# A change to a kernel

A Trainium2 kernel in raw Bass for eight cores. Each change is traced through the code before it is run; then its result is given, and at the end why.

## The inputs

From the reference program:

~~~python
kernel_name = 'mk_seq_preln_d1_jaxref_4096_63f434'
def setup_inputs(seed: int = 0):
    np.random.seed(seed)
    _w = jnp.asarray
    def _L0_attn_setup():
        import jax, jax.numpy as jnp
        import numpy as np
        HIDDEN = 4096
        NHQ = 32
        NHKV = 8
        HEAD_DIM = HIDDEN // NHQ
        THETA = 10000.0
        def _rope(x, theta_base):
            b, h, s, d = x.shape
            inv_freq = 1.0 / theta_base ** (jnp.arange(0, d, 2, dtype=jnp.float32)[:d // 2] / d)
            freqs = jnp.arange(s, dtype=jnp.float32)[:, None] * inv_freq[None, :]
            cos = jnp.cos(freqs).astype(x.dtype)
            sin = jnp.sin(freqs).astype(x.dtype)
            x1, x2 = (x[..., :d // 2], x[..., d // 2:])
            return jnp.concatenate([x1 * cos - x2 * sin, x2 * cos + x1 * sin], axis=-1)
        key = jax.random.key(seed)
        ks = jax.random.split(key, 5)
        std = 1.0 / np.sqrt(HIDDEN)
        x = jax.random.normal(ks[0], (2, 2048, HIDDEN), dtype=jnp.float32)
        Wq = jax.random.normal(ks[1], (HIDDEN, HIDDEN), dtype=jnp.float32) * std
        Wk = jax.random.normal(ks[2], (HIDDEN, NHKV * HEAD_DIM), dtype=jnp.float32) * std
        Wv = jax.random.normal(ks[3], (HIDDEN, NHKV * HEAD_DIM), dtype=jnp.float32) * std
        Wo = jax.random.normal(ks[4], (HIDDEN, HIDDEN), dtype=jnp.float32) * std
        return {'x': x, 'Wq': Wq, 'Wk': Wk, 'Wv': Wv, 'Wo': Wo}
    _L0_attn_in = _L0_attn_setup()
    def _L0_ffn_setup():
        import jax, jax.numpy as jnp
        import numpy as np
        LORA_R = 16
        SCALE = 16.0 / np.sqrt(16.0)
        NUM_EXPERTS = 4
        TOP_K = 2
        IN_F = 4096
        OUT_F = 4096
        key = jax.random.key(seed)
        k_x, k_a, k_b, k_r = jax.random.split(key, 4)
        x = jax.random.normal(k_x, (2, 2048, IN_F), dtype=jnp.float32)
        A = jax.random.normal(k_a, (NUM_EXPERTS, LORA_R, IN_F), dtype=jnp.float32) * (1.0 / np.sqrt(IN_F))
        B = jax.random.normal(k_b, (NUM_EXPERTS, OUT_F, LORA_R), dtype=jnp.float32) * 0.02
        Wr = jax.random.normal(k_r, (NUM_EXPERTS, IN_F), dtype=jnp.float32) * 0.02
        return {'x': x, 'A': A, 'B': B, 'Wr': Wr}
    _L0_ffn_in = _L0_ffn_setup()
    _d = {
        "L0_attn_x": _L0_attn_in["x"],
        "L0_attn_Wq": _L0_attn_in["Wq"],
        "L0_attn_Wk": _L0_attn_in["Wk"],
        "L0_attn_Wv": _L0_attn_in["Wv"],
        "L0_attn_Wo": _L0_attn_in["Wo"],
        "L0_ffn_A": _L0_ffn_in["A"],
        "L0_ffn_B": _L0_ffn_in["B"],
        "L0_ffn_Wr": _L0_ffn_in["Wr"],
    }
    _x0 = _d["L0_attn_x"]
    _d["L0_attn_x"] = jax.random.normal(jax.random.fold_in(jax.random.key(seed), 1), (8, 2048, 4096), dtype=_x0.dtype)
    del _x0
    return _d
~~~

## The kernel

This version passes the check below. Parts that the changes do not touch are left out, as marked.

~~~python
import numpy as np
import ml_dtypes
import concourse.bass as bass
import concourse.mybir as mybir
from concourse.bass_utils import run_bass_kernel_spmd
BFNP = ml_dtypes.bfloat16
F32 = mybir.dt.float32
F32R = mybir.dt.float32r
BF16 = mybir.dt.bfloat16
AX = mybir.AxisListType.X
OP = mybir.AluOpType
AF = mybir.ActivationFunctionType
NEG_SHIFT = -16.0
EPS = 1e-5
D = 4096
S = 2048
NCH = D // 128
NKV = 8
NG = 4
NT = S // 128
NE = 4
R = 16
ER = NE * R
EW = ER + NE + 1
SCL = float(1.0 / np.sqrt(128.0))
GQ = (1, 2, 3, 0)
TILES = tuple(4 * g + jl for g in range(NG) for jl in (3, 2, 1, 0))
STEPS = [(tp, j, i) for tp, j in enumerate(TILES) for i in range(j + 1)]
NSTEP = len(STEPS)
ENDS = [sum(j + 1 for j in TILES[:tp + 1]) - 1 for tp in range(NT)]
ONES_AT = {ENDS[tp] + 3: tp for tp in range(NT)}
OUT_AT = {ENDS[tp] + 5: tp for tp in range(NT)}
NTICK = NSTEP + 5
def stage_units(k):
    q = [(k, "Q", h, g) for h in range(4) for g in GQ]
    if k == 0:
        return [(k, c, 0, g) for g in range(NG) for c in "KV"] + q
    return q + [(k, c, 0, g) for c in "KV" for g in range(NG)]
UNITS = [u for k in range(NKV) for u in stage_units(k)]
NU = len(UNITS)
UNIT_NO = {u: n for n, u in enumerate(UNITS)}
ROPED = [u for u in UNITS if u[1] != "V"]
ROPE_NO = {u: n for n, u in enumerate(ROPED)}
HEADS = []
for u in UNITS:
    if u[:3] not in HEADS:
        HEADS.append(u[:3])
HEAD_NO = {hd: n for n, hd in enumerate(HEADS)}
FIRST_UNIT = {hd: min(n for n, u in enumerate(UNITS) if u[:3] == hd) for hd in HEADS}
FINAL_UNIT = {hd: max(n for n, u in enumerate(UNITS) if u[:3] == hd) for hd in HEADS}
NBLK = 4 * len(HEADS)
def ropes_ready(k, g):
    need = [(k, "K", 0, gg) for gg in range(g + 1)] + [(k, "Q", h, g) for h in range(4)]
    return max(ROPE_NO[u] for u in need) + 1
def adds_of(tp):
    return max(1, TILES[tp])
ADDS_THROUGH = [sum(adds_of(t) for t in range(tp + 1)) for tp in range(NT)]
ADDS_STAGE = ADDS_THROUGH[-1]
def adds_at(step):
    k, s = divmod(step, NSTEP)
    tp, j, i = STEPS[s]
    before = ADDS_THROUGH[tp] - adds_of(tp)
    return k * ADDS_STAGE + before + max(1, i)
def blk_slot(b):
    return b if b < 8 else (b - 8) % 7
def blk_fill(b):
    return sum(1 for x in range(b + 1) if blk_slot(x) == blk_slot(b))
def unit_ticks(n):
    k, pos = divmod(n, 24)
    if n < 24 or (n < NU and pos >= 16):
        return 0, 0, 0
    if n < NU:
        return k - 1, NTICK * pos // 16, NTICK * (pos + 1) // 16
    u = n - NU
    first = 0 if u == 0 else min(NTICK, 16 + 5 * (u - 1))
    return 7, first, min(NTICK, 16 + 5 * u)
def by_dve(n):
    return 2 + n % 2
def evacs_dve(n):
    return sum(by_dve(m) for m in range(n))
def evacs_act(n):
    return 4 * n - evacs_dve(n)
NH = 39
NW = 3
NOUT = 8
NPU = NG * 32
def deltas_in(u):
    g, j = divmod(u, 32)
    if g == 0 or j < 2 or j > 10:
        return range(0)
    a = 0 if j == 2 else 2 + 4 * (j - 3)
    return range((g - 1) * 32 + a, (g - 1) * 32 + min(32, 2 + 4 * (j - 2)))
def build_program():
    nc = bass.Bass("TRN2", target_bir_lowering=False)
    x_d = nc.dram_tensor("x", [S, D], F32, kind="ExternalInput").ap()
    xt_d = nc.dram_tensor("xt", [NG, 32, 128, 512], F32, kind="ExternalInput").ap()
    wqkv_d = nc.dram_tensor("wqkv", [NKV, 6, 128, D], F32, kind="ExternalInput").ap()
    wo_d = nc.dram_tensor("wo", [32, 128, D], F32, kind="ExternalInput").ap()
    awr_d = nc.dram_tensor("awr", [128, NCH * EW], F32, kind="ExternalInput").ap()
    bcat_d = nc.dram_tensor("bcat", [128, D // 2], F32, kind="ExternalInput").ap()
    cost_d = nc.dram_tensor("cost", [128, S], F32, kind="ExternalInput").ap()
    sint_d = nc.dram_tensor("sint", [128, S], F32, kind="ExternalInput").ap()
    iden_d = nc.dram_tensor("iden", [128, 128], BF16, kind="ExternalInput").ap()
    idenf_d = nc.dram_tensor("idenf", [EW, EW], F32, kind="ExternalInput").ap()
    tri_d = nc.dram_tensor("tri", [128, 128], BF16, kind="ExternalInput").ap()
    out_d = nc.dram_tensor("out", [NG, 32, 128, 512], F32, kind="ExternalOutput").ap()
    wos_d = nc.dram_tensor("wos", [32, 128, D], BF16, kind="Internal").ap()
    ao_d = nc.dram_tensor("aod", [NG, 128, 28 * 512], BF16, kind="Internal").ap()
    backing_h = nc.sbuf_tensor("backing", [128, 212800], mybir.dt.uint8).__enter__()
    base_addr = nc.lookup_mloc(backing_h).addr
    def at(name, cols, dtype, off):
        size = 2 if dtype == BF16 else 4
        assert off + cols * size <= 212800 and off % 4 == 0
        return nc.alloc_sbuf_tensor_at(name, [128, cols], dtype, offset=base_addr + off)
    XQ = 131072
    EO = XQ + 28672
    KO = EO + 4096
    TO = KO + 8192
    WR = TO + 16384
    ES = WR + 14336
    RC = ES + 4096
    TT = RC + 2048
    CO = TT + 2048
    xnT = at("xnT", NG * NCH * 512, BF16, 0)
    qslot = {(0, 0): at("q_0", 2048, BF16, XQ)}
    qslot[(1, 0)] = qslot[(0, 0)]
    for par in range(2):
        for g in range(1, NG):
            qslot[(par, g)] = at(f"q{par}_{g}", 2048, BF16, XQ + 4096 * (1 + 3 * par + g - 1))
    stage_off = [XQ, XQ + 16384, 3 * 32768, 3 * 32768 + 16384]
    xs = [at(f"xs{i}", D, F32, o) for i, o in enumerate(stage_off)]
    xsn = [at(f"xsn{i}", D if i < 3 else 2 * D, BF16, o) for i, o in enumerate(stage_off)]
    ering = [at(f"e{i}", 512, BF16, EO + 1024 * i) for i in range(4)]
    kt = at("kt", S, BF16, KO)
    vt = at("vt", S, BF16, KO + 4096)
    cost = at("cost_sb", S, F32, TO)
    sint = at("sint_sb", S, F32, TO + 8192)
    wblk = [at(f"wb{i}", 1024, BF16, WR + 2048 * i if i < 7 else ES) for i in range(8)]
    esum = [at(f"esum{i}", 512, F32R, ES + 2048 * i) for i in range(3)]
    esumf = [t[:, :].bitcast(F32) for t in esum]
    rcp = [at(f"rcp{i}", 512, F32, ES + 2048 * i) for i in range(3)]
    tb = [at(f"t{i}", 512, BF16, TT + 1024 * i) for i in range(2)]
    onesf = at("onesf", 128, F32, TT)
    iden = at("iden_sb", 128, BF16, CO)
    tri = at("tri_sb", 128, BF16, CO + 256)
    onesr = at("onesr", 128, F32R, CO + 512)
    onesb = at("onesb", 128, BF16, CO + 1024)
    bst = at("bst", 48, F32, CO + 1280)
# ... lines 149 to 157 left out
    h_off = ([28672, 30720] + [32768 + 2048 * i for i in range(16)]
             + [65536 + 8192 + 2048 * i for i in range(12)]
             + [3 * 32768 + 28672, 3 * 32768 + 30720] + [WR + 2048 * i for i in range(7)])
    h_free = ([UNIT_NO[(7, "V", 0, 0)]] * 2 + [UNIT_NO[(7, "V", 0, 1)]] * 16
              + [UNIT_NO[(7, "V", 0, 2)]] * 12 + [NU - 1] * 9)
    h = [at(f"h{i}", 512, F32, o) for i, o in enumerate(h_off)]
    wob = [at(f"wo{i}", D, BF16, o) for i, o in enumerate([TO, TO + 8192, 65536])]
    AQ = XQ + 4096
# ... lines 166 to 171 left out
    idenf = at("idenf_sb", EW, F32, AQ + 4416 + 7168 + 288)
    bcat = at("bcat_sb", D // 2, BF16, EO)
    midsb = at("midsb", 512, F32, KO)
    gcm = at("gcm", 272, F32, KO + 2048)
# ... lines 176 to 179 left out
    bank = [nc.psum_tensor(f"bank{i}", [128, 512], F32).__enter__()[:, :] for i in range(8)]
    pbank, sbank, obank = bank[0:2], bank[2:4], bank[4:6]
    nbank, mbank = bank[6], bank[7]
    def obank_no(t):
        return (4, 5, 7)[t % NT % 3] if t < 7 * NT else 4 + t % 2
    def obank_of(t):
        return bank[obank_no(t)]
    def obank_before(t):
        return max([x for x in range(max(0, t - NT), t) if obank_no(x) == obank_no(t)], default=-1)
    lnbank = [b.bitcast(BF16) for b in bank[2:6]]
    mbank_bf = mbank.bitcast(BF16)
    dbank = bank[2:6]
    def sem(name):
        return nc.semaphore(name).__enter__()
# ... lines 194 to 196 left out
    s_awr, s_bcat = sem("awr_in"), sem("bcat_in")
    s_x = [sem(f"x{i}_in") for i in range(4)]
    s_w = [sem(f"w{i}_in") for i in range(8)]
    s_conv = [sem(f"wo_kept{i}") for i in range(4)]
# ... lines 201 to 208 left out
    s_prj, s_blk = sem("unit_done"), sem("block_used")
    s_rr, s_rope = sem("rope_products"), sem("rope_done")
    s_vT, s_vtp, s_ve = sem("vT_evac"), sem("v_transposed"), sem("v_evac")
    s_sc, s_ex, s_tri_v, s_pv, s_es = (sem("scores_done"), sem("exp_done"), sem("tri_done"),
                                       sem("pv_done"), sem("rowsum_add"))
    s_n, s_ln, s_rcp, s_ao = sem("rowsum_bcast"), sem("rowsum_ln"), sem("rowsum_rcp"), sem("ao_done")
# ... lines 215 to 221 left out
    s_dl, s_la = sem("delta_mm"), sem("delta_add")
    def qhead(k, g, hh, p0=0, p1=128):
        return qslot[(k % 2, g)][p0:p1, hh * 512:(hh + 1) * 512]
    def qtile(k, g, jl):
        return qslot[(k % 2, g)][:, :].rearrange("p (h t) -> p h t", t=512)[
            :, :, jl * 128:(jl + 1) * 128]
    def heads4(ap):
        return ap.rearrange("p (h q) -> p h q", q=128)
    def xchunk(g, ci):
        if g == NG - 1:
            return xnT[:, g * NCH * 512:(g + 1) * NCH * 512].rearrange(
                "p (j c) -> p j c", j=4)[:, :, ci * 128:(ci + 1) * 128]
        return heads4(xnT[:, (g * NCH + ci) * 512:(g * NCH + ci + 1) * 512])
    def xnT_place(n, q):
        g, jl = divmod(n, 4)
        if g == NG - 1:
            c0 = g * NCH * 512 + jl * D + q * 1024
            return heads4(xnT[:, c0:c0 + 1024])
        return xnT[:, (g * NCH + q * 8) * 512:(g * NCH + q * 8 + 8) * 512].rearrange(
            "p (a t) -> p a t", t=512)[:, :, jl * 128:(jl + 1) * 128]
    def x_fill(n):
        return (n % 4, n // 4 + 1) if n < 12 else ((0, 4), (1, 4), (3, 4), (0, 5))[n - 12]
    def xs_half(n, half):
        if n == 14:
            return xsn[3][:, (4096 if half else 6144) + 0:(6144 if half else 8192)]
        return xsn[x_fill(n)[0]][:, half * 2048:(half + 1) * 2048]
    GATE_OPS = 18
    def tensor_program(e):
        def tile_transposes(n, q):
            src = xs_half(n, q // 2)
            e.wait_ge(s_xn, 2 * n + 2 if n == 14 else 2 * n + q // 2 + 1)
            if n and q < by_dve(n - 1):
                e.wait_ge(s_evd, evacs_dve(n - 1) + q + 1)
            elif n:
                e.wait_ge(s_eva, evacs_act(n - 1) + q - by_dve(n - 1) + 1)
            for c in range(8):
                m = nc.tensor.transpose(lnbank[q][:, c * 128:(c + 1) * 128],
                                        src[:, (q % 2 * 8 + c) * 128:(q % 2 * 8 + c + 1) * 128],
                                        iden[:, :])
            m.then_inc(s_tp, 1)
        def score(step):
            k, s = divmod(step, NSTEP)
            tp, j, i = STEPS[s]
            g, jl = divmod(j, 4)
            if tp % 4 == 0 and i == 0:
                e.wait_ge(s_rope, ropes_ready(k, g))
            if step >= 2:
                e.wait_ge(s_ex, step - 1)
            nc.tensor.matmul(heads4(sbank[step % 2]), kt[:, i * 128:(i + 1) * 128],
                             qtile(k, g, jl), start=True, stop=True).then_inc(s_sc, 1)
        def values(step):
            k, s = divmod(step, NSTEP)
            tp, j, i = STEPS[s]
            t = k * NT + tp
            if i == 0 and obank_before(t) >= 0:
                e.wait_ge(s_ao, obank_before(t) + 1)
            if i == 0 and tp == 2 and t < 7 * NT:
                e.wait_ge(s_ve, 4 * k + 4)
            if i == 0 and tp % 4 == 0:
                e.wait_ge(s_ve, k * 4 + j // 4 + 1)
            e.wait_ge(s_ex, step + 1)
            if i == j:
                e.wait_ge(s_tri_v, t + 1)
            nc.tensor.matmul(obank_of(t), vt[:, i * 128:(i + 1) * 128], ering[step % 4][:, :],
                             start=(i == 0), stop=(i == j)).then_inc(s_pv, 1)
        def row_sums(t):
            k, tp = divmod(t, NT)
            e.wait_ge(s_es, k * ADDS_STAGE + ADDS_THROUGH[tp])
            if t:
                e.wait_ge(s_ln, t)
            nc.tensor.matmul(nbank, onesr[:, :], esum[t % 3][:, :],
                             start=True, stop=True).then_inc(s_n, 1)
        def tick(k, s):
            if s < NSTEP:
                score(k * NSTEP + s)
            if s in ONES_AT:
                row_sums(k * NT + ONES_AT[s])
            if 2 <= s < NSTEP + 2:
                values(k * NSTEP + s - 2)
        def v_transposes(n):
            k, c, hh, g = UNITS[n]
            nv = k * 4 + g
            e.wait_ge(s_vT, nv + 1)
            if nv:
                e.wait_ge(s_ve, nv)
            if k and c == "V" and g == 0:
                e.wait_ge(s_ao, k * NT)
            for a in range(4):
                m = nc.tensor.transpose(mbank_bf[:, a * 128:(a + 1) * 128],
                                        tb[nv % 2][:, a * 128:(a + 1) * 128], iden[:, :])
            m.then_inc(s_vtp, 1)
        def tick_slots(n, span):
            k, a, b = unit_ticks(n)
            at_mm = {}
            for x in range(a, b):
                at_mm.setdefault((2 * (x - a) + 1) * span // (2 * (b - a)), []).append(x)
            return k, at_mm
        def bank_free(n):
            if n < 2:
                return
            u = UNITS[n - 2]
            if u[1] == "V":
                e.wait_ge(s_vT, u[0] * 4 + u[3] + 1)
            else:
                e.wait_ge(s_rr, 3 * (ROPE_NO[u] + 1))
        def delta_pair(d):
            g, j = divmod(d, 32)
# ... lines 329 to 334 left out
            block = slice((j // 2) * 128, (j // 2 + 1) * 128)
            nc.tensor.matmul(dbank[d % 4], bcat[0:64, block], gmidT[0:64, :],
                             start=True, stop=True).then_inc(s_dl, 1)
            nc.tensor.matmul(dbank[d % 4 + 1], bcat[64:128, block], gmidT[64:128, :],
                             start=True, stop=True).then_inc(s_dl, 1)
        def mid_product(u):
            g, j = divmod(u, 32)
            e.wait_ge(s_d, u + 1)
            if u == 0:
                e.wait_ge(s_awr, 16)
            nc.tensor.matmul(mbank[0:EW, :], awr[:, j * EW:(j + 1) * EW], dring[u % 3][:, :],
                             start=(j == 0), stop=(j == 31)).then_inc(s_mid, 1)
        def shift_product(g):
            e.wait_ge(s_hb, g + 1)
            if g == 0:
                e.wait_ge(s_ve, 4 * NKV)
            else:
                e.wait_ge(s_me, g)
            nc.tensor.matmul(mbank, onesb[:, :], dring[(g * 32) % 3][:, :],
                             start=True, stop=True).then_inc(s_shm, 1)
        def column_sums():
            e.wait_ge(s_ln, NKV * NT)
            for ci in range(NCH):
                m = nc.tensor.matmul(nbank[:, 0:EW], onesb[:, :], awr[:, ci * EW:(ci + 1) * EW],
                                     start=(ci == 0), stop=(ci == NCH - 1))
            m.then_inc(s_cs, 1)
        def token_stats(g):
# ... lines 362 to 368 left out
            for t in range(4):
                nc.tensor.transpose(nbank[:, t * EW:(t + 1) * EW],
                                    midsb[0:EW, t * 128:(t + 1) * 128], idenf[0:EW, 0:EW])
            for t in range(4):
                m = nc.tensor.matmul(nbank[:, 4 * EW + t:4 * EW + t + 1],
                                     ssq[:, t * 128:(t + 1) * 128], onec[:, 0:1],
                                     start=True, stop=True)
            m.then_inc(s_st, 1)
        def gmid_transposes(g):
            e.wait_ge(s_gv, GATE_OPS * (g + 1))
            if g == 0:
                e.wait_ge(s_ex, NKV * NSTEP)
            else:
                e.wait_ge(s_la, g * 32)
            for p0 in (0, 64):
                for t in range(4):
                    m = nc.tensor.matmul(dbank[3][p0:p0 + 64, t * 128:(t + 1) * 128],
                                         gmid[:, t * 64:(t + 1) * 64], iden[:, :],
                                         start=True, stop=True)
            m.then_inc(s_gt, 1)
# ... lines 389 to 392 left out
        for n, (k, c, hh, g) in enumerate(UNITS):
# ... lines 394 to 400 left out
            for ci in range(NCH):
# ... lines 402 to 407 left out
                if ci == NCH - 1:
                    m.then_inc(s_prj, 1)
                elif final and ci % 8 == 7:
                    m.then_inc(s_blk, 1)
                for s in at_mm.get(ci, ()):
                    tick(ka, s)
# ... lines 414 to 417 left out
        for u in range(NPU):
# ... lines 419 to 428 left out
            for ci in range(NCH):
                if j == 0 and ci == 28:
                    e.wait_ge(s_ao, 7 * NT + 4 * (g + 1))
                src = aoT[g % 2][:, ci * 512:(ci + 1) * 512] if ci < 28 else qhead(7, g, ci - 28)
                m = nc.tensor.matmul(pbank[u % 2], wob[u % NW][:, ci * 128:(ci + 1) * 128], src,
# ... lines 434 to 461 left out
    def scalar_program(e):
        def normalise(n, between):
            p = n % 2
            b = x_fill(n)[0]
            e.wait_ge(s_ag, n + 1)
            nc.scalar.activation(lnv[p], agg[p][:, 1:2], AF.Ln,
                                 bias=cvals[:, 0:1]).then_inc(s_ln1, 1)
            e.wait_ge(s_ln1, 2 * n + 1)
            nc.scalar.activation(rstd[p], lnv[p], AF.Exp,
                                 scale=cvals[:, 1:2]).then_inc(s_ln1, 1)
            e.wait_ge(s_ln1, 2 * n + 2)
# ... lines 473 to 482 left out
        def evac_xnT(n):
            for q in range(by_dve(n), 4):
                e.wait_ge(s_tp, 4 * n + q + 1)
                nc.scalar.activation(xnT_place(n, q), heads4(lnbank[q]), AF.Identity).then_inc(s_eva, 1)
        def evac_vT(n):
            k, c, hh, g = UNITS[n]
            nv = k * 4 + g
            e.wait_ge(s_prj, n + 1)
            if k == 0:
                e.wait_ge(s_rope, ROPE_NO[(0, "K", 0, g)] + 1)
            else:
                e.wait_ge(s_rope, ROPE_NO[(k, "K", 0, NG - 1)] + 1)
            if nv >= 2:
                e.wait_ge(s_vtp, nv - 1)
            nc.scalar.activation(tb[nv % 2][:, :], pbank[n % 2], AF.Identity).then_inc(s_vT, 1)
        def evac_v(n):
            k, c, hh, g = UNITS[n]
            nv = k * 4 + g
            e.wait_ge(s_vtp, nv + 1)
            if k:
                e.wait_ge(s_pv, k * NSTEP)
            nc.scalar.activation(vt[:, g * 512:(g + 1) * 512], mbank_bf[:, 0:512],
                                 AF.Identity).then_inc(s_ve, 1)
        def exponentials(step):
            e.wait_ge(s_sc, step + 1)
            if step >= 4:
                e.wait_ge(s_pv, step - 3)
                e.wait_ge(s_es, adds_at(step - 4))
            nc.scalar.activation(ering[step % 4][:, :], sbank[step % 2], AF.Exp,
                                 bias=cvals[:, 3:4], scale=cvals[:, 2:3]).then_inc(s_ex, 1)
        def inverse_sums(t):
            e.wait_ge(s_n, t + 1)
            nc.scalar.activation(rcp[t % 3][:, :], nbank, AF.Ln).then_inc(s_ln, 1)
            e.wait_ge(s_ln, t + 1)
            nc.scalar.activation(rcp[t % 3][:, :], rcp[t % 3][:, :], AF.Exp, scale=-1.0).then_inc(s_rcp, 1)
        def tick(k, s):
            if s < NSTEP:
                exponentials(k * NSTEP + s)
            if s in ONES_AT:
                inverse_sums(k * NT + ONES_AT[s])
        def square(u):
            g, j = divmod(u, 32)
            e.wait_ge(s_d, u + 1)
            if j == 0:
# ... lines 527 to 535 left out
        def evac_mid(g):
            e.wait_ge(s_mid, 32 * (g + 1))
            if g:
                e.wait_ge(s_st, g)
            nc.scalar.activation(midsb[0:EW, :], mbank[0:EW, :], AF.Identity).then_inc(s_me, 1)
        def gate_rows(g):
            e.wait_ge(s_gv, GATE_OPS * g + 4)
            nc.scalar.activation(gsm[:, 16:20], gsm[:, 12:16], AF.Ln,
                                 bias=cvals[:, 0:1]).then_inc(s_gr, 1)
            e.wait_ge(s_gr, 2 * g + 1)
            nc.scalar.activation(gsm[:, 20:24], gsm[:, 16:20], AF.Exp,
                                 scale=cvals[:, 1:2]).then_inc(s_gr, 1)
            e.wait_ge(s_gv, GATE_OPS * g + 13)
            nc.scalar.activation(gsm[:, 64:80], gsm[:, 48:64], AF.Exp).then_inc(s_gx, 1)
        def evac_gmidT(g):
            e.wait_ge(s_gt, g + 1)
            if g:
                e.wait_ge(s_dl, 32 * g)
            nc.scalar.activation(gmidT[:, :], dbank[3], AF.Identity).then_inc(s_gte, 1)
        e.wait_ge(s_cv, 8)
        nc.scalar.activation(small[:, 17:18], onec, AF.Ln)
        for n in range(NT):
            def between(n=n):
                if n:
                    evac_xnT(n - 1)
            normalise(n, between)
            if n in (8, 12):
                evac_vT(UNIT_NO[(0, "V", 0, (n - 8) // 4)])
            if n in (9, 13):
                evac_v(UNIT_NO[(0, "V", 0, (n - 9) // 4)])
        evac_xnT(NT - 1)
        evac_vT(UNIT_NO[(0, "V", 0, 2)])
        evac_v(UNIT_NO[(0, "V", 0, 2)])
        evac_vT(UNIT_NO[(0, "V", 0, 3)])
        for n in range(8, NU):
            k, a, b = unit_ticks(n)
            half = (a + b) // 2
            for s in range(a, half):
                tick(k, s)
            if UNITS[n - 1][1] == "V":
                evac_v(n - 1)
            for s in range(half, b):
                tick(k, s)
            if UNITS[n][1] == "V":
                evac_vT(n)
        for u in range(NPU):
# ... lines 582 to 604 left out
    def vector_program(e):
        def stats(n):
            p = n % 2
            b, fill = x_fill(n)
            if n:
                e.wait_ge(s_x[b], 16 * fill)
                e.wait_ge(s_ag, n)
            else:
                e.wait_ge(s_xh, 16)
            for su in range(8):
                if n == 0 and su == 4:
                    e.wait_ge(s_x[b], 16)
                nc.vector.bn_stats(bst[:, 6 * su:6 * (su + 1)],
                                   xs[b][:, 512 * su:512 * (su + 1)]).then_inc(s_bn, 1)
            e.wait_ge(s_bn, 8 * (n + 1))
            if n >= 2:
                e.wait_ge(s_rs, n - 1)
            nc.vector.bn_aggr(agg[p], bst[:, :]).then_inc(s_ag, 1)
            e.wait_ge(s_ag, n + 1)
            nc.vector.tensor_scalar(nmean[p], agg[p][:, 0:1], -1.0, 0.0,
                                    OP.mult, OP.add).then_inc(s_nm, 1)
        def evac_xnT(n, q):
            e.wait_ge(s_tp, 4 * n + q + 1)
            nc.vector.tensor_copy(xnT_place(n, q), heads4(lnbank[q])).then_inc(s_evd, 1)
        def rope(n):
            k, c, hh, g = UNITS[n]
            no = ROPE_NO[UNITS[n]]
            p = pbank[n % 2]
            c0 = g * 512
            e.wait_ge(s_prj, n + 1)
            if k == 0 and c == "K":
                e.wait_ge(s_cos[g], 16)
                e.wait_ge(s_sin[g], 16)
            if no:
                e.wait_ge(s_rope, no)
            if k == 0 and c == "K" and g:
                e.wait_ge(s_vtp, g)
            elif (k == 0 and hh == 0 and g == GQ[0]) or (k and c == "Q" and hh == 0 and g == GQ[0]):
                e.wait_ge(s_vtp, 4 * k if k else 4)
            nc.vector.tensor_tensor(tb[0][:, :], p, cost[:, c0:c0 + 512], OP.mult).then_inc(s_rr, 1)
            nc.vector.tensor_tensor(tb[1][0:64, :], p[64:128, :], sint[64:128, c0:c0 + 512],
                                    OP.mult).then_inc(s_rr, 1)
            nc.vector.tensor_tensor(tb[1][64:128, :], p[0:64, :], sint[0:64, c0:c0 + 512],
                                    OP.mult).then_inc(s_rr, 1)
            if c == "K":
                dst = kt[:, c0:c0 + 512]
                if k:
                    e.wait_ge(s_sc, k * NSTEP)
            else:
                dst = qhead(k, g, hh)
                if g == 0 and k:
                    e.wait_ge(s_aod[0], 16 * k)
                elif g and k >= 2:
                    e.wait_ge(s_aod[g], 16 * (k - 1))
            e.wait_ge(s_rr, 3 * (no + 1))
            nc.vector.tensor_tensor(dst, tb[0][:, :], tb[1][:, :], OP.add).then_inc(s_rope, 1)
        def accumulate(step):
            k, s = divmod(step, NSTEP)
            tp, j, i = STEPS[s]
            t = k * NT + tp
            er = ering[step % 4]
            e.wait_ge(s_ex, step + 1)
            if i == j:
                nc.vector.tensor_tensor(heads4(er[:, :]), heads4(er[:, :]),
                                        tri[:, :].unsqueeze(1).broadcast_to([128, 4, 128]),
                                        OP.mult).then_inc(s_tri_v, 1)
                e.wait_ge(s_tri_v, t + 1)
            if i == 0 and j:
                return
            if i <= 1 and t >= 3:
                e.wait_ge(s_ao, t - 2)
            if i == 0:
                nc.vector.tensor_copy(esum[t % 3][:, :], er[:, :]).then_inc(s_es, 1)
            elif i == 1:
                nc.vector.tensor_tensor(esum[t % 3][:, :], ering[(step - 1) % 4][:, :], er[:, :],
                                        OP.add).then_inc(s_es, 1)
            else:
                e.wait_ge(s_es, adds_at(step) - 1)
                nc.vector.tensor_tensor(esum[t % 3][:, :], esumf[t % 3], er[:, :],
                                        OP.add).then_inc(s_es, 1)
        def attention_out(t):
            k, tp = divmod(t, NT)
            g, jl = divmod(TILES[tp], 4)
            e.wait_ge(s_rcp, t + 1)
            e.wait_ge(s_pv, k * NSTEP + ENDS[tp] + 1)
            nc.vector.tensor_tensor(qtile(k, g, jl), heads4(obank_of(t)), heads4(rcp[t % 3][:, :]),
                                    OP.mult).then_inc(s_ao, 1)
        def tick(k, s):
            if s in OUT_AT:
                attention_out(k * NT + OUT_AT[s])
            if s < NSTEP:
                accumulate(k * NSTEP + s)
        def residual(u):
            hs = h[u % NH]
            e.wait_ge(s_xl[u % NOUT], 16 * (u // NOUT + 1))
            e.wait_ge(s_wo, u + 1)
            nc.vector.tensor_tensor(hs[:, :], pbank[u % 2], hs[:, :], OP.add).then_inc(s_h, 1)
        def cast_first(g):
            u = g * 32
            e.wait_ge(s_h, u + 1)
            if u >= 3:
                e.wait_ge(s_mid, u - 2)
                e.wait_ge(s_sq, u - 2)
            else:
                e.wait_ge(s_aod[1], 16 * 7)
                e.wait_ge(s_aod[2], 16 * 7)
                e.wait_ge(s_aod[3], 16 * 7)
            nc.vector.tensor_copy(dring[u % 3][:, :], h[u % NH][:, :]).then_inc(s_hb, 1)
        def shift_copy(g):
            e.wait_ge(s_shm, g + 1)
            nc.vector.tensor_copy(shift[:, :], mbank).then_inc(s_sh, 1)
            e.wait_ge(s_sh, g + 1)
        def centre(u):
            e.wait_ge(s_h, u + 1)
            if u >= 3:
                e.wait_ge(s_mid, u - 2)
                e.wait_ge(s_sq, u - 2)
            elif u:
                e.wait_ge(s_vtp, 4 * NKV)
            nc.vector.tensor_tensor(dring[u % 3][:, :], h[u % NH][:, :], shift[:, :],
                                    OP.subtract).then_inc(s_d, 1)
        def gates(g):
# ... lines 727 to 733 left out
            def row(c):
                return gsm[:, c:c + 4]
            def row3(c, shape):
                return row(c).unsqueeze(2).broadcast_to(shape)
            def grid(c):
                return gsm[:, c:c + 16].rearrange("p (t v) -> p t v", v=NE)
# ... lines 740 to 742 left out
            nc.vector.tensor_scalar(row(0).unsqueeze(2), mt[:, :, EW - 1:EW], 1.0 / D, 0.0,
                                    OP.mult, OP.add).then_inc(s_gv, 1)
            nc.vector.tensor_scalar(row(4), nbank[:, 4 * EW:4 * EW + 4], 1.0 / D, 0.0,
                                    OP.mult, OP.add).then_inc(s_gv, 1)
            e.wait_ge(s_gv, n0 + 2)
            nc.vector.tensor_tensor(row(8), row(0), row(0), OP.mult).then_inc(s_gv, 1)
            e.wait_ge(s_gv, n0 + 3)
            nc.vector.tensor_tensor(row(12), row(4), row(8), OP.subtract).then_inc(s_gv, 1)
            nc.vector.tensor_tensor(tm, csum[:, 0:EW - 1].unsqueeze(1).broadcast_to(sums),
                                    row3(0, sums), OP.mult).then_inc(s_gv, 1)
            e.wait_ge(s_gv, n0 + 5)
            nc.vector.tensor_tensor(cm, mt[:, :, 0:EW - 1], tm, OP.subtract).then_inc(s_gv, 1)
            e.wait_ge(s_gv, n0 + 6)
            e.wait_ge(s_gr, 2 * g + 2)
            nc.vector.tensor_tensor(cm, cm, row3(20, sums), OP.mult).then_inc(s_gv, 1)
            e.wait_ge(s_gv, n0 + 7)
            nc.vector.tensor_reduce(row(24), lg, AX, OP.max).then_inc(s_gv, 1)
# ... lines 760 to 762 left out
            nc.vector.scalar_tensor_tensor(grid(32), grid(32), -1e30, lg,
                                           OP.mult, OP.add).then_inc(s_gv, 1)
            e.wait_ge(s_gv, n0 + 10)
            nc.vector.tensor_reduce(row(28), grid(32), AX, OP.max).then_inc(s_gv, 1)
# ... lines 767 to 770 left out
            e.wait_ge(s_gx, g + 1)
            nc.vector.tensor_tensor(grid(96), grid(64), grid(80), OP.mult).then_inc(s_gv, 1)
            e.wait_ge(s_gv, n0 + 14)
            nc.vector.tensor_reduce(row(112), grid(96), AX, OP.add).then_inc(s_gv, 1)
# ... lines 775 to 777 left out
            nc.vector.scalar_tensor_tensor(grid(96), grid(96), 4.0, row3(116, four),
                                           OP.mult, OP.mult).then_inc(s_gv, 1)
            e.wait_ge(s_gv, n0 + 17)
            if g:
                e.wait_ge(s_gt, g)
            nc.vector.tensor_tensor(
                gmid[:, :].rearrange("p (t a r) -> p t a r", t=4, a=NE),
                cm[:, :, 0:ER].rearrange("p t (a r) -> p t a r", r=R),
                grid(96).unsqueeze(3).broadcast_to([128, 4, NE, R]), OP.mult).then_inc(s_gv, 1)
        def add_delta(d):
            hs = h[d % NH]
            e.wait_ge(s_dl, d + 1)
            nc.vector.tensor_tensor(hs[:, :], dbank[d % 4], hs[:, :], OP.add).then_inc(s_la, 1)
        nc.vector.memset(onesf[:, :], 1.0).then_inc(s_cv, 1)
        nc.vector.memset(onesb[:, :], 1.0 / 128.0).then_inc(s_cv, 1)
        nc.vector.memset(onec[:, :], 1.0).then_inc(s_cv, 1)
        nc.vector.memset(cvals[:, 0:1], EPS).then_inc(s_cv, 1)
        nc.vector.memset(cvals[:, 1:2], -0.5).then_inc(s_cv, 1)
        nc.vector.memset(cvals[:, 2:3], SCL).then_inc(s_cv, 1)
        nc.vector.memset(cvals[:, 3:4], NEG_SHIFT).then_inc(s_cv, 1)
        e.wait_ge(s_cv, 7)
        nc.vector.tensor_copy(onesr[:, :], onesf[:, :]).then_inc(s_cv, 1)
        e.wait_ge(s_cv, 8)
        for n in range(NT):
            stats(n)
            if n in (6, 10, 14):
                rope(UNIT_NO[(0, "K", 0, (n - 6) // 4)])
            if n:
                for q in range(by_dve(n - 1)):
                    evac_xnT(n - 1, q)
        for q in range(by_dve(NT - 1)):
            evac_xnT(NT - 1, q)
        rope(UNIT_NO[(0, "K", 0, 3)])
        e.wait_ge(s_tri, 16)
        for n in range(8, NU):
            k, a, b = unit_ticks(n)
            for s in range(a, b):
                tick(k, s)
            if UNITS[n][1] != "V":
                rope(n)
        for u in range(NPU):
            g, j = divmod(u, 32)
            k, a, b = unit_ticks(NU + u)
            for s in range(a, b):
                tick(k, s)
            for d in deltas_in(u):
                add_delta(d)
            if g and j == 1:
                gates(g - 1)
            if j == 1:
                shift_copy(g)
                centre(u - 1)
            residual(u)
            if j == 0:
# ... lines 832 to 834 left out
            if u == 31:
                e.wait_ge(s_cs, 1)
                nc.vector.tensor_scalar(csum[:, :], nbank[:, 0:EW], 128.0, 0.0,
                                        OP.mult, OP.add).then_inc(s_csd, 1)
        gates(NG - 1)
        for d in range(96, 128):
            add_delta(d)
    def sync_program(e):
        def load_x(n):
            b, fill = x_fill(n)
            if n >= 4:
                prev = max(m for m in range(n) if x_fill(m)[0] == b)
                e.wait_ge(s_tp, 4 * (prev + 1))
            if n == 0:
                e.dma_start(xs[0][:, 0:2048], x_d[0:128, 0:2048]).then_inc(s_xh, 16)
                e.dma_start(xs[0][:, 2048:4096], x_d[0:128, 2048:4096]).then_inc(s_x[0], 16)
                return
            e.dma_start(xs[b][:, :], x_d[n * 128:(n + 1) * 128, :]).then_inc(s_x[b], 16)
        def load_tables(g):
            cols = slice(g * 512, (g + 1) * 512)
            e.dma_start(cost[:, cols], cost_d[:, cols]).then_inc(s_cos[g], 16)
            e.dma_start(sint[:, cols], sint_d[:, cols]).then_inc(s_sin[g], 16)
        def load_wo(u):
            buf = u % NW
            if u == 0:
                e.wait_ge(s_rope, len(ROPED))
                for i in range(4):
                    e.wait_ge(s_conv[i], 16 * 32)
            elif u == 2:
                e.wait_ge(s_prj, UNIT_NO[(7, "V", 0, 2)] + 1)
            elif u >= NW:
                e.wait_ge(s_wo, u - NW + 1)
            e.dma_start(wob[buf][:, :], wos_d[u % 32:u % 32 + 1, :, :]).then_inc(s_wol[buf], 16)
        def load_ao(g):
            if g == 0:
                e.wait_ge(s_prj, UNIT_NO[(7, "V", 0, 0)] + 1)
            elif g == 1:
                e.wait_ge(s_prj, NU)
            else:
                e.wait_ge(s_wo, 32 * (g - 1))
            e.wait_ge(s_aod[g], 16 * 7)
            e.dma_start(aoT[g % 2][:, :], ao_d[g:g + 1, :, :]).then_inc(s_aol[g % 2], 16)
        def load_xt(u):
            g, j = divmod(u, 32)
            if u < NH:
                e.wait_ge(s_prj, h_free[u] + 1)
            else:
                e.wait_ge(s_out[(u - NH) % NOUT], 16 * ((u - NH) // NOUT + 1))
            if u >= NOUT:
                e.wait_ge(s_h, u - NOUT + 1)
            e.dma_start(h[u % NH][:, :], xt_d[g:g + 1, j:j + 1, :, :]).then_inc(s_xl[u % NOUT], 16)
        def store(d):
            g, j = divmod(d, 32)
            e.wait_ge(s_la, d + 1)
            if d >= NOUT:
                e.wait_ge(s_out[d % NOUT], 16 * (d // NOUT))
            e.dma_start(out_d[g:g + 1, j:j + 1, :, :], h[d % NH][:, :]).then_inc(s_out[d % NOUT], 16)
        load_x(0)
        e.dma_start(iden[:, :], iden_d[:, :]).then_inc(s_iden, 16)
        e.dma_start(tri[:, :], tri_d[:, :]).then_inc(s_tri, 16)
        for n in range(1, 4):
            load_x(n)
        for n in range(4, NT):
            load_x(n)
            if n % 4 == 0:
                load_tables(n // 4 - 1)
        load_tables(NG - 1)
        for k in range(7):
            for g in range(NG):
                e.wait_ge(s_ao, k * NT + 4 * (g + 1))
                e.dma_start(ao_d[g:g + 1, :, k * 2048:(k + 1) * 2048],
                            qslot[(k % 2, g)][:, :]).then_inc(s_aod[g], 16)
# ... lines 907 to 919 left out
            if j == 2 and g < 3:
                load_ao(g + 1)
            if u + 4 < NPU:
                load_xt(u + 4)
        for d in range(96, 128):
            store(d)
        for i in range(NOUT):
            e.wait_ge(s_out[i], 16 * (NPU // NOUT))
    def gpsimd_program(e):
        conv = 0
        for b in range(NBLK):
            hd, q = divmod(b, 4)
            k, c, hh = HEADS[hd]
            col = {"Q": hh, "K": 4, "V": 5}[c]
            if b >= 8:
                prev = b - 8 if b < 15 else b - 7
                phd, pq = divmod(prev, 4)
                if pq == 3:
                    e.wait_ge(s_prj, FINAL_UNIT[HEADS[phd]] + 1)
                else:
                    e.wait_ge(s_blk, 3 * phd + pq + 1)
            if b == 0:
                e.wait_ge(s_x[1], 16)
            e.dma_start(wblk[blk_slot(b)][:, :],
                        wqkv_d[k:k + 1, col:col + 1, :, q * 1024:(q + 1) * 1024]
                        ).then_inc(s_w[blk_slot(b)], 16)
            if b >= 32 and conv < 128:
                j, cq = divmod(conv, 4)
                if conv >= 4:
                    e.wait_ge(s_conv[conv % 4], 16 * (conv // 4))
                e.dma_start(wos_d[j:j + 1, :, cq * 1024:(cq + 1) * 1024],
                            wo_d[j:j + 1, :, cq * 1024:(cq + 1) * 1024]
                            ).then_inc(s_conv[conv % 4], 16)
                conv += 1
        for i in (1, 2, 3):
            e.wait_ge(s_aod[i], 16 * 7)
        e.dma_start(awr[:, :], awr_d[:, :]).then_inc(s_awr, 16)
        for u in range(NPU):
# ... lines 958 to 963 left out
            if u == 30:
                e.wait_ge(s_pv, NKV * NSTEP)
                e.wait_ge(s_es, NKV * ADDS_STAGE)
                e.dma_start(bcat[:, :], bcat_d[:, :]).then_inc(s_bcat, 16)
    with nc.Block() as block:
        @block.tensor
        def _(e):
            tensor_program(e)
        @block.scalar
        def _(e):
            scalar_program(e)
        @block.vector
        def _(e):
            vector_program(e)
        @block.sync
        def _(e):
            sync_program(e)
        @block.gpsimd
        def _(e):
            gpsimd_program(e)
    return nc
def make_tables():
# ... lines 986 to 990 left out
    sinv = np.sin(fr).astype(np.float32)
    cost = np.ascontiguousarray(np.concatenate([cosv.T, cosv.T], axis=0))
    sint = np.ascontiguousarray(np.concatenate([sinv.T, -sinv.T], axis=0))
    iden = np.eye(128, dtype=np.float32).astype(BFNP)
    idenf = np.eye(EW, dtype=np.float32)
    m = np.arange(128)[:, None]
    q = np.arange(128)[None, :]
    tri = (q >= m).astype(np.float32).astype(BFNP)
    return cost, sint, iden, idenf, tri
def column_blocks(w):
    n = w.shape[1] // 128
    return np.ascontiguousarray(
        w.reshape(NCH, 128, n, 128).transpose(2, 1, 0, 3).reshape(n, 128, D))
def make_inputs(wq, wk, wv, wo, A, B, Wr):
    cost, sint, iden, idenf, tri = make_tables()
    q = column_blocks(wq).reshape(NKV, 4, 128, D)
    kk = column_blocks(wk).reshape(NKV, 1, 128, D)
    vv = column_blocks(wv).reshape(NKV, 1, 128, D)
    wqkv = np.ascontiguousarray(np.concatenate([q, kk, vv], axis=1))
    a = np.concatenate([A.transpose(2, 0, 1).reshape(D, ER), Wr.T,
# ... lines 1011 to 1042 left out
~~~

## The check

Each version is built for the chip and then run in the instruction-level simulator with its race detector on. The run must end, and the outputs must be finite and agree with the reference within bounds. A version can fail by a data race, a semaphore race, a deadlock, NaN or inf, wrong values, a read of memory that it has not written, or a refusal by the build. The simulator fills memory that was never written with NaN and refuses most reads of bytes that still belong to an earlier tile. The race detector takes semaphore waits and drains, with what follows from them, as order. Queue order serves between TensorE's matmuls and transposes, except in the row-tile case below; on another engine it does not order a compute instruction's write after an earlier compute instruction's read, whatever the distance. It also counts as data races, when nothing orders them, two engines on one PSUM bank and 32-partition quadrant, reads included; two matmuls from different row tiles of one tiling mode into one bank and quadrant; and two Pool instructions in which different Q7 cores both read or both write the same 16 partitions, the cores being counted from each operand's start partition. A wait on an engine's compute instruction covers its earlier compute instructions. Most reads of SBUF or PSUM bytes last written under another tensor's name are refused, padding included.

## Change 1, to the kernel above

~~~diff
--- before.py
+++ after.py
@@ -28,9 +28,10 @@
 STEPS = [(tp, j, i) for tp, j in enumerate(TILES) for i in range(j + 1)]
 NSTEP = len(STEPS)
 ENDS = [sum(j + 1 for j in TILES[:tp + 1]) - 1 for tp in range(NT)]
-ONES_AT = {ENDS[tp] + 3: tp for tp in range(NT)}
-OUT_AT = {ENDS[tp] + 5: tp for tp in range(NT)}
-NTICK = NSTEP + 5
+LATER = [0 if tp == 1 else 1 for tp in range(NT)]
+ONES_AT = {ENDS[tp] + 3 + LATER[tp]: tp for tp in range(NT)}
+OUT_AT = {ENDS[tp] + 5 + LATER[tp]: tp for tp in range(NT)}
+NTICK = NSTEP + 6
 def stage_units(k):
     q = [(k, "Q", h, g) for h in range(4) for g in GQ]
     if k == 0:
@@ -296,8 +297,8 @@
                 score(k * NSTEP + s)
             if s in ONES_AT:
                 row_sums(k * NT + ONES_AT[s])
-            if 2 <= s < NSTEP + 2:
-                values(k * NSTEP + s - 2)
+            if 3 <= s < NSTEP + 3:
+                values(k * NSTEP + s - 3)
         def v_transposes(n):
             k, c, hh, g = UNITS[n]
             nv = k * 4 + g
@@ -626,10 +627,9 @@
         def evac_xnT(n, q):
             e.wait_ge(s_tp, 4 * n + q + 1)
             nc.vector.tensor_copy(xnT_place(n, q), heads4(lnbank[q])).then_inc(s_evd, 1)
-        def rope(n):
+        def rope_cos(n):
             k, c, hh, g = UNITS[n]
             no = ROPE_NO[UNITS[n]]
-            p = pbank[n % 2]
             c0 = g * 512
             e.wait_ge(s_prj, n + 1)
             if k == 0 and c == "K":
@@ -641,11 +641,16 @@
                 e.wait_ge(s_vtp, g)
             elif (k == 0 and hh == 0 and g == GQ[0]) or (k and c == "Q" and hh == 0 and g == GQ[0]):
                 e.wait_ge(s_vtp, 4 * k if k else 4)
-            nc.vector.tensor_tensor(tb[0][:, :], p, cost[:, c0:c0 + 512], OP.mult).then_inc(s_rr, 1)
-            nc.vector.tensor_tensor(tb[1][0:64, :], p[64:128, :], sint[64:128, c0:c0 + 512],
+            nc.vector.tensor_tensor(tb[0][:, :], pbank[n % 2], cost[:, c0:c0 + 512],
                                     OP.mult).then_inc(s_rr, 1)
-            nc.vector.tensor_tensor(tb[1][64:128, :], p[0:64, :], sint[0:64, c0:c0 + 512],
-                                    OP.mult).then_inc(s_rr, 1)
+        def rope_sin(n, lo, hi):
+            c0 = UNITS[n][3] * 512
+            nc.vector.tensor_tensor(tb[1][lo:lo + 64, :], pbank[n % 2][hi:hi + 64, :],
+                                    sint[hi:hi + 64, c0:c0 + 512], OP.mult).then_inc(s_rr, 1)
+        def rope_add(n):
+            k, c, hh, g = UNITS[n]
+            no = ROPE_NO[UNITS[n]]
+            c0 = g * 512
             if c == "K":
                 dst = kt[:, c0:c0 + 512]
                 if k:
@@ -658,6 +663,20 @@
                     e.wait_ge(s_aod[g], 16 * (k - 1))
             e.wait_ge(s_rr, 3 * (no + 1))
             nc.vector.tensor_tensor(dst, tb[0][:, :], tb[1][:, :], OP.add).then_inc(s_rope, 1)
+        def rope(n):
+            rope_cos(n)
+            rope_sin(n, 0, 64)
+            rope_sin(n, 64, 0)
+            rope_add(n)
+        def rope_part(n, part):
+            if part == 0:
+                rope_cos(n)
+            elif part == 1:
+                rope_sin(n, 0, 64)
+            elif part == 2:
+                rope_sin(n, 64, 0)
+            elif part == 3:
+                rope_add(n)
         def accumulate(step):
             k, s = divmod(step, NSTEP)
             tp, j, i = STEPS[s]
@@ -800,11 +819,11 @@
         e.wait_ge(s_cv, 8)
         for n in range(NT):
             stats(n)
-            if n in (6, 10, 14):
-                rope(UNIT_NO[(0, "K", 0, (n - 6) // 4)])
             if n:
                 for q in range(by_dve(n - 1)):
                     evac_xnT(n - 1, q)
+            if n in (6, 10, 14):
+                rope(UNIT_NO[(0, "K", 0, (n - 6) // 4)])
         for q in range(by_dve(NT - 1)):
             evac_xnT(NT - 1, q)
         rope(UNIT_NO[(0, "K", 0, 3)])
@@ -813,7 +832,9 @@
             k, a, b = unit_ticks(n)
             for s in range(a, b):
                 tick(k, s)
-            if UNITS[n][1] != "V":
+                if n % 24:
+                    rope_part(n - 1, s - a)
+            if UNITS[n][1] != "V" and (n < 24 or n % 24 >= 15):
                 rope(n)
         for u in range(NPU):
             g, j = divmod(u, 32)
@@ -938,8 +959,9 @@
                     e.wait_ge(s_prj, FINAL_UNIT[HEADS[phd]] + 1)
                 else:
                     e.wait_ge(s_blk, 3 * phd + pq + 1)
-            if b == 0:
-                e.wait_ge(s_x[1], 16)
+            if b < 8:
+                buf, fill = x_fill(b)
+                e.wait_ge(s_x[buf], 16 * fill)
             e.dma_start(wblk[blk_slot(b)][:, :],
                         wqkv_d[k:k + 1, col:col + 1, :, q * 1024:(q + 1) * 1024]
                         ).then_inc(s_w[blk_slot(b)], 16)
~~~

### Trace

1. Hunks in order.
 - `LATER`, `ONES_AT`, `OUT_AT`, `NTICK` 141→142: row sums and attention outputs move one tick later, except for tp 1.
 - PE `tick`: `values` lags scores by 3, not 2. This touches banks 4, 5, 7, `ering` and `s_pv`.
 - `rope` is split into `rope_cos`, `rope_sin` twice and `rope_add` (`tb`, `pbank`, `s_rr`, `s_rope`), plus `rope_part`.
 - Prologue: K ropes at n = 6, 10, 14 go after `evac_xnT`.
 - Main Vector loop: rope of n-1 is spread over unit n's ticks.
 - Pool: the first eight weight loads wait on `s_x[buf]`.

2. Tick tables. ENDS = 3, 6, 8, 9, 17, 24, 30, 35, 47, 58, 68, 77, 93, 108, 122, 135 and NSTEP = 136. ONES_AT keys are 7, 9, 12, 13, 21, ..., 139. OUT_AT keys are 9, 11, 14, 15, 23, 30, ..., 141. All are distinct and in tp order. The last values are at tick 138 and the last output at 141, below NTICK 142. No tick is lost.

3. Does a four-deep `ering` survive the lag? `exponentials(s)` waits `s_pv >= s-3`, meaning values(s-4), which PE issues at tick s-1. `score(s)` waits for exp(s-2). values(s-3) at tick s needs exp(s-3), already runnable. For s = 9, exp needs values(5) from tick 8. The `s_es` wait `adds_at(5)` needs Vector's work of earlier ticks only. No cycle arises, and the overwrite is still guarded.

4. Does Vector wait on itself? `accumulate` has `if i <= 1 and t >= 3: e.wait_ge(s_ao, t - 2)`. For tp 3, step 9 (i = j = 0) needs output 0, issued at tick 9 ahead of `accumulate`. For tp 4, step 10 returns early and step 11 needs output 1, issued at tick 11: this is what the exception in `LATER` buys. tp 5 at step 19 needs output 2 (tick 14), and tp 6 at step 26 needs output 3 (tick 15). Later tiles have more room than tp 5. Next-stage tp 0 needs tp 13's output at tick 114 of the stage before.

5. Output banks with three in rotation: tp 3 begins at PE tick 12 and reuses tp 0's bank (output tick 9). tp 4 begins at 13 and reuses tp 1's (11). tp 5 begins at 21 and reuses tp 2's (14). All closed by `e.wait_ge(s_ao, obank_before(t) + 1)` with a producer that needs no later PE work.

6. Stage 7 has only banks 4 and 5. tp 2 at tick 10 needs output 0 (tick 9), and tp 3 at tick 12 needs output 1 (11). tp 4, step 10, is issued at PE tick 13 but needs output 2 at Vector tick 14. Is this a cycle? Vector must finish accumulate(13): exp(13) needs score(13), issued before `values` in PE tick 13, and `s_pv >= 10`, values(9) of tick 12. Output 2 needs row_sums(2) at tick 12 and values(8) at tick 11. Everything precedes the blocked matmul. Vector ticks 0 to 15 all lie in tail unit 0, so no residual stands between 13 and 14. It closes. Later, tp 6 at 28 needs 23, and tp 8 at 39 needs 36.

7. Tail: PE waits `s_ao, 7 * NT + 4 * (g + 1)` at j = 0, ci = 28. For g = 0 that is output 3, now Vector tick 15, which lies behind accumulate(14) and so needs score(14) of PE tick 14. Does PE issue tick 14 before ci = 28? The slot is `(2 * (x - a) + 1) * span // (2 * (b - a))`. With span 28, tick 14 is at ci 25 and tick 15 at ci 27: safe. With span 32, tick 14 would be at ci 29, after the wait: a hang. The call that sets span for the tail is among the left-out lines. That span is a parameter at all, though both loops run NCH, leans to a shorter value there, but the printed lines do not decide.

8. End of tail: tick 141 now falls in u = 26 (16 + 5·25 = 141). Only `attention_out(127)` runs there, with values(135) and row_sums(127) issued in u = 25. The next dependents wait explicitly or follow on Vector. `column_sums` waits `s_ln, NKV * NT`.

9. Coverage of deferred ropes. For k ≥ 1, positions 0..14 are Q units; each is roped in the next unit, which has 8 or 9 ticks, so parts 0..3 all run. Position 15 takes part 0..3 of position 14 in its ticks, then `rope(n)` itself. K units at 16..19 use `rope(n)`. Units below 24 rope directly. At n % 24 = 0 the previous unit is V or, at n = 24, an already-roped Q. Each rope runs once, in ROPED order.

10. `pbank` reuse: unit n+1 overwrites unit n-1's bank after `bank_free` waits `s_rr, 3 * (ROPE_NO[u] + 1)`. Those products are made in the first three ticks of unit n, whose PE ticks are issued before unit n+1. `rope_cos` waits `s_prj` before any read; the sine parts follow that wait on the same engine. Meanwhile PE writes the other bank.

11. `tb` reuse across interleaved ticks: no tick touches `tb`. `rope_cos` waits `s_rope, no` for the previous add, and `rope_add` waits for all three products. ACT's `evac_vT` waits for K's last rope of its stage, and the first Q rope waits `s_vtp, 4 * k`. All retained.

12. Could deferral overwrite live q? Position 3 (g = 0) is roped in unit 4, after ticks beyond 35; it waits `s_aod[0], 16 * k`, fed by outputs through tick 15. For g ≥ 1 the `s_aod[g]` wait remains. Scores of a stage wait `ropes_ready`, and the last ropes finish before its first tick.

13. Prologue move: K0's rope now follows tile 5's evacuation. Its dependents are unit 2's `bank_free`, whose xnT group needs tiles 4..7, and ACT's `evac_vT` at n = 8. Tile 5 does not depend on them. K1 after tile 9 and K2 after tile 13 repeat the pattern.

14. Pool waits: b = 0..3 need x loads 0..3, b = 4..7 the second fills, count 32. Load 7 needs tile 3 transposed, which precedes unit 0; unit 1 alone needs blocks 4..7. No cycle, and each second fill follows completion of the first, so the counts are unambiguous.

15. Weighing: every printed dependency closes. The riskiest new access is stage 7's tp 4 taking bank 4 while output 2 sits one Vector tick later; `obank_before` with score issued before `values` closes it. The remaining doubt is the unseen span at ci = 28, which would be a hang. The forecast is a pass.

Verdict before the run: it passes the check (chance of passing: 79 in 100).

### Result

The version passed the check. It also gave the right result on a Trainium2 chip.

## Why change 1 passed

A near version deadlocked:

~~~text
DeadlockException: Deadlock detected!
simulate(): machine quiescent with 5 timeline(s) still parked — deadlock:
  Core 0: DVE waits for an instruction of its own.
  Core 0: DVE is stuck at I-23776 (EventSemaphore, just before kernel.py:683): ao_done (Sem180) is 1 and must be >= 2. DVE I-23780 (TensorTensor, kernel.py:694) would add 1, but comes 4 instructions after this wait, on the same engine; 126 more instructions would add to it.
[cut]
~~~

From that version to this one (the hunks that bear on the fault; 14 others are left out):

~~~diff
--- before.py
+++ after.py
@@ -29,6 +29,7 @@
 NSTEP = len(STEPS)
 ENDS = [sum(j + 1 for j in TILES[:tp + 1]) - 1 for tp in range(NT)]
-ONES_AT = {ENDS[tp] + 3: tp for tp in range(NT)}
-OUT_AT = {ENDS[tp] + 6: tp for tp in range(NT)}
+LATER = [0 if tp == 1 else 1 for tp in range(NT)]
+ONES_AT = {ENDS[tp] + 3 + LATER[tp]: tp for tp in range(NT)}
+OUT_AT = {ENDS[tp] + 5 + LATER[tp]: tp for tp in range(NT)}
 NTICK = NSTEP + 6
 def stage_units(k):
~~~

The easy place to break is Vector's program order. In `accumulate`, `if i <= 1 and t >= 3: e.wait_ge(s_ao, t - 2)` guards reuse of `esum[t % 3]`. The awaited increment comes from `attention_out` on the same engine, so it must stand earlier in the stream.

For tp 4 the wait falls at step 11 (`i == 1`, since `i == 0 and j` returns at step 10). There `s_ao` must reach 2, which is output 1. `LATER` is 0 for tp 1, so `OUT_AT` puts it at 6 + 5 = 11, and `tick` runs `attention_out` before `accumulate`. The other early tiles hold: tp 3 waits at step 9 for output 0 at tick 9; tp 5 waits at step 19 for output 2 at tick 14.

The near version used `ENDS[tp] + 6` for every tile, so output 1 came at tick 12, behind accumulate(11). Its message fits: `ao_done` is 1 and must be >= 2, and the increment "comes 4 instructions after this wait, on the same engine". The 126 further increments match 128 outputs less the first two. That an engine issues its stream in order, so a wait cannot be met by its own later instruction, is what the message shows.

The other 14 hunks are not printed, but the wait, its count and the tick of output 1 account for the message without them.

The trace in hindsight. Step 4 decided it: it ran the `s_ao` wait tile by tile and said the tp 1 exception buys step 11, the exact wait on which the near version stuck.

Step 11 is false at "waits for K's last rope of its stage" for stage 0: there `evac_vT` waits only for `ROPE_NO[(0, "K", 0, g)] + 1`, its own group, and the first Q rope there waits for 4 (`4 * k if k else 4`). Step 14 is false at "unit 1 alone needs blocks 4..7": they belong to head V of stage 0, used by units 1, 3, 5 and 7. Neither changes the outcome.

Step 7 rested on the left-out span; the pass settles that score(14) is issued before the `ci == 28` wait. Step 13 leaned partly on left-out Tensor lines for the order of transposes and units; the pass shows no deadlock there.

To carry over. When a software-pipelined stage is moved later, check every wait whose increment comes from the same engine, tile by tile: the shortest tiles run out of room first, and the increment must stand earlier in that engine's own stream.
